# A change to a kernel

A Trainium2 kernel in raw Bass. Each change is traced through the code before it is run; then its result is given, and at the end why.

## The inputs

The reference program's inputs, by name, type and shape:

~~~text
x: float32 [8, 128, 512]
ctx_4096: float32 [8, 128, 512]
pos_BxS2: int32 [8, 128]
mask_BxSxS2_bk0: bool [8, 128, 128]
mask_Bx1x4096_ff1: float32 [8, 1, 512]
mask_BxSxS2_ik0: int32 [8, 128, 128]
L0_xattn_position_bias: float32 [32, 128, 128]
L0_xattn_ln_weight: float32 [512]
L0_xattn_w_q: float32 [4096, 512]
L0_xattn_w_k: float32 [4096, 512]
L0_xattn_w_v: float32 [4096, 512]
L0_xattn_w_out: float32 [512, 4096]
L0_ffn_W_base: float32 [512, 512]
L0_ffn_b_base: float32 [512]
L0_ffn_W_router: float32 [8, 512]
L0_ffn_b_router: float32 [8]
L0_ffn_lora_A: float32 [8, 512, 16]
L0_ffn_lora_B: float32 [8, 16, 512]
L1_xattn_Wq: float32 [64, 128]
L1_xattn_bq: float32 [64]
L1_xattn_Wk: float32 [64, 128]
L1_xattn_bk: float32 [64]
L1_xattn_Wv: float32 [64, 128]
L1_xattn_bv: float32 [64]
L1_xattn_Wo: float32 [128, 64]
L1_xattn_bo: float32 [128]
L1_ffn_weight: int8 [512, 512]
L1_ffn_weight_scales: float16 [512]
L1_ffn_bias: float16 [1, 512]
L2_xattn_Wq: float32 [512, 4096]
L2_xattn_Wk: float32 [512, 1024]
L2_xattn_Wv: float32 [512, 1024]
L2_xattn_Wo: float32 [4096, 512]
L2_ffn_w1: float32 [1376, 512]
L2_ffn_w2: float32 [1376, 512]
L2_ffn_w3: float32 [512, 1376]
L3_xattn_Wq: float32 [512, 4096]
L3_xattn_Wk: float32 [512, 1024]
L3_xattn_Wv: float32 [512, 1024]
L3_xattn_Wo: float32 [4096, 512]
L3_xattn_q_norm_w: float32 [128]
L3_xattn_k_norm_w: float32 [128]
L3_ffn_A_w: float32 [512, 512]
L3_ffn_B_w: float32 [512, 512]
L3_ffn_Wq_w: float32 [16, 512]
L3_ffn_keys: float32 [64, 16]
~~~

## The kernel

This version passes the check below. Parts that the changes do not touch are left out, as marked.

~~~python
import math
from contextlib import ExitStack
import numpy as np
import concourse.bass as bass
from concourse import mybir
F32 = mybir.dt.float32
F32R = mybir.dt.float32r
BF16 = mybir.dt.bfloat16
F16 = mybir.dt.float16
I32 = mybir.dt.int32
I8 = mybir.dt.int8
U8 = mybir.dt.uint8
# ... lines 13 to 15 left out
P = 128
NB = 8
D = 512
DC = D // P
NT = NB * P
BANK = 512
H = 32
HI, LO = 0, 1
# ... lines 24 to 32 left out
class Steps:
    def __init__(self, engine, sem, base=0):
        self.engine, self.sem, self.base, self.n = engine, sem, base, 0
    def mark(self, ins):
        ins.then_inc(self.sem, 1)
        self.n += 1
    def wait(self):
        self.engine.wait_ge(self.sem, self.base + self.n)
class Stage:
    def __init__(self, nc, name):
        self.nc, self.name, self.ctx, self.sems = nc, name, ExitStack(), []
    def sem(self, name):
        s = self.nc.alloc_semaphore(name=f"{self.name}_{name}")
        self.sems.append(s)
        return s
    def sb(self, name, shape, dt=F32):
        return self.ctx.enter_context(self.nc.sbuf_tensor(f"{self.name}_{name}", shape, dt))
    def ps(self, name, shape, dt=F32):
        return self.ctx.enter_context(self.nc.psum_tensor(f"{self.name}_{name}", shape, dt))
    def close(self):
        self.ctx.close()
        self.nc.clear_and_free_semaphores(self.sems)
        self.nc.all_engine_barrier()
def mm3(nc, out, lhs, rhs, first=True, last=True):
    for i, (a, b) in enumerate(PASSES):
        ins = nc.tensor.matmul(out, lhs(a), rhs(b), start=first and i == 0, stop=last and i == 2)
    return ins
class Norm:
    def __init__(self, st, space, name=""):
# ... lines 62 to 65 left out
        self.var_ready, self.rstd_ready = st.sem(name + "var_ready"), st.sem(name + "rstd_ready")
        self.half_set = st.sem(name + "half_set")
# ... lines 68 to 79 left out
    def rstd_on_gpsimd(self, nc, pool):
        pool.wait_ge(self.half_set, 1)
        pool.wait_ge(self.var_ready, 1)
        nc.gpsimd.tensor_tensor(self.rstd, self.var, self.half, ALU.pow).then_inc(self.rstd_ready, 1)
    def apply(self, nc, b, out, x):
        return nc.vector.tensor_scalar(out, x[:, b, :], self.mv[:, b, 0:1], self.rstd[:, b:b + 1],
                                       ALU.subtract, ALU.mult)
class CarriedNorm(Norm):
    def __init__(self, st, space, name, half_set):
        super().__init__(st, space, name)
        self.own, self.half_set = st.sem(name + "own"), half_set
    def take_on_vector(self, nc, b, x):
        nc.vector.bn_stats(self.stats[:, b, :], x[:, b, :]).then_inc(self.own, 1)
    def half_on_vector(self, nc, dve, g):
        bs = slice(4 * g, 4 * g + 4)
        dve.wait_ge(self.own, 8 * g + 4)
        for b in range(4 * g, 4 * g + 4):
            nc.vector.bn_aggr(self.mv[:, b, :], self.stats[:, b, :]).then_inc(self.own, 1)
        dve.wait_ge(self.own, 8 * g + 8)
        nc.vector.tensor_scalar(self.var[:, bs], self.mv[:, bs, 1], 1e-5, None, ALU.add).then_inc(self.var_ready, 1)
    def half_on_gpsimd(self, nc, pool, g):
# ... lines 101 to 103 left out
        nc.gpsimd.tensor_tensor(self.rstd[:, bs], self.var[:, bs], self.half[:, bs], ALU.pow).then_inc(self.rstd_ready, 1)
class TransposedNorm:
    def __init__(self, nc, st, norm, x, ident, h_t, banks, h):
        self.nc, self.x, self.ident, self.h_t, self.h = nc, x, ident, h_t, h
        self.tp = [bank.rearrange("p (c n) -> p c n", c=DC) for bank in banks]
        self.norm = norm
        self.h_ready, self.tp_ready, self.hi_done, self.lo_done = (
# ... lines 111 to 148 stand in the diff
SIZES0 = [8] * 24
SIZES2 = [8] * 8 + [2]
assert sum(SIZES0) + sum(SIZES2) == NF4_BLOCKS
def counted(keys):
    return {key: n + 1 for n, key in enumerate(keys)}
class Rounding:
    SCALE = 2.0 ** 60
    def __init__(self, nc, st, at, flat_in, rounded, first, sizes, early, ring):
        code = np.array(NF4_CODE, np.float32)
        bounds = ((code[:-1] + code[1:]) * np.float32(0.5)).astype(np.float32)
# ... lines 159 to 162 left out
        self.nc, self.flat_in, self.rounded, self.first, self.sizes = nc, flat_in, rounded, first, sizes
# ... lines 164 to 172 left out
        self.loaded = [st.sem("nf_loaded0"), st.sem("nf_loaded1")]
        self.stored = [st.sem("nf_stored0"), st.sem("nf_stored1")]
        self.shifts_set, self.own, self.v_ready, self.t_ready, self.t_used, self.done = (
            st.sem(n) for n in ("nf_shifts_set", "nf_own", "nf_v_ready", "nf_t_ready", "nf_t_used", "nf_done"))
# ... lines 177 to 185 left out
    def load(self, act, p):
        act.dma_start(self.w[:, p % 2, 0:self.width(p)], self.flat_in[:, self.columns(p)]).then_inc(self.loaded[p % 2], 16)
    def store(self, act, p):
        act.wait_ge(self.done, p + 1)
        act.dma_start(self.rounded[:, self.columns(p)], self.acc[:, p % 2, 0:self.width(p)]).then_inc(self.stored[p % 2], 16)
# ... lines 191 to 226 left out
    def on_vector(self, dve, count):
        nc = self.nc
        for p, u in self.units(self.dve_at, count):
            cols, blocks = slice(0, self.width(p)), self.sizes[p]
            w, acc = self.w[:, p % 2, cols], self.acc[:, p % 2, cols]
            w_blocks, acc_blocks = (a.rearrange("p (b i) -> p b i", i=NF4_BLOCK) for a in (w, acc))
            top, inv = self.top[:, p % 2, 0:blocks], self.inv[:, 0:blocks]
            def spread(scales):
                return scales[:, :, None].broadcast_to([P, blocks, NF4_BLOCK])
            if u == 0:
                steps = Steps(dve, self.own, 4 * p)
                dve.wait_ge(self.loaded[p % 2], 16 * (p // 2 + 1))
                if p > 0:
                    dve.wait_ge(self.v_ready, p)
                if p > 1:
                    dve.wait_ge(self.done, p - 1)
                steps.mark(nc.vector.tensor_reduce(top, w_blocks, AX.X, ALU.max, apply_absolute_value=True))
                steps.wait()
                steps.mark(nc.vector.tensor_scalar(inv, top, 0.0, None, ALU.is_equal))
                steps.wait()
                steps.mark(nc.vector.tensor_tensor(inv, inv, top, ALU.add))
                steps.wait()
                steps.mark(nc.vector.reciprocal(inv, inv))
                steps.wait()
            elif u == 1:
                nc.vector.tensor_tensor(w_blocks, w_blocks, spread(inv), ALU.mult).then_inc(self.v_ready, 1)
            elif u == NF4_UNITS - 1:
                dve.wait_ge(self.t_used, 15 * (p + 1))
                nc.vector.tensor_tensor(acc_blocks, acc_blocks, spread(top), ALU.mult).then_inc(self.done, 1)
            else:
                i = u - 2
                m = 15 * p + i
                inner, outer = (ALU.max, ALU.min) if i < self.zero else (ALU.min, ALU.max)
                c, t = self.terms[i][1], self.t[:, m % self.ring, cols]
                dve.wait_ge(self.t_ready, m + 1)
                if i == 0:
                    if p >= 2:
                        dve.wait_ge(self.stored[p % 2], 16 * (p // 2))
                    ins = nc.vector.tensor_scalar(acc, t, c, 0.0, inner, outer)
                else:
                    dve.wait_ge(self.t_used, m)
                    ins = nc.vector.scalar_tensor_tensor(acc, t, c, acc, inner, outer)
                ins.then_inc(self.t_used, 1)
        self.dve_at += count
    def finish(self, act):
        self.store(act, len(self.sizes) - 1)
# ... lines 273 to 278 stand in the diff
    order += [("k", 1), ("q", 1), ("k", 2), ("q", 2)]
    for h in range(H):
        order += [("o", h)]
# ... lines 282 to 293 left out
def bias_tiles():
# ... lines 295 to 297 left out
    for h in range(H):
        order += [("o", h // 2 - 1, b) for b in range(4, NB)] if h == H - 2 else []
        order += [("v", *key) for key in bias_values(h)]
        order += halves("q", h + 2) + halves("k", h + 2) if h + 2 < H else []
# ... lines 302 to 308 stand in the diff
        return nc.alloc_sbuf_tensor_at(f"a0_{name}", shape, dt, offset=free_at + offset)
    v = at(0, "v", [P, 2, NB, 4 * P])
    raw = at(32 * KB, "raw", [P, 4, D])
# ... lines 312 to 328 left out
    place = [112 * KB]
    def next_at(name, shape, dt=F32):
# ... lines 331 to 339 left out
    ptv = st.ps("ptv", [P, 2, BANK])
    ph = [t[:, n, :].rearrange("p (c n) -> p c n", c=DC) for t in (pscore, ptv) for n in range(2)]
    norm = Norm(st, space)
    raw_loaded = [st.sem(f"raw_loaded{n}") for n in range(4)]
    ctx_loaded = [st.sem(f"ctx_loaded{n}") for n in range(DC)]
    bias_loaded = [st.sem("bias_loaded0"), st.sem("bias_loaded1")]
    (x_loaded, ident_loaded, lnw_loaded, mask_loaded, ctx_hi, ctx_lo, split_own, split_done, a_ready, kept, added, bias_ready,
     neg_set, s_ready, s_used, shift_ready, exp_done, inv_ready, norm_done, t_ready, pt_done, o_ready, o_hi, o_taken, own,
     own_norm, ln_ready, ssq_ready, ms_ready, r2_ready, h_ready, hp_ready, h_hi, h_lo) = (st.sem(n) for n in (
# ... lines 349 to 354 stand in the diff
    kept_count = counted([key for key in tiles if key[0] != "o"])
    added_count = counted([key for key in tiles if key[0] == "o"])
    def bank(key):
        return pa[:, (made_count[key] - 1) % BIAS_RING, :]
    with nc.Block() as block:
        @block.sync
        def _(sp):
# ... lines 362 to 365 left out
            for n, key in enumerate(weights):
                if n >= 4:
                    sp.wait_ge(split_done, n - 3)
                sp.dma_start(raw[:, n % 4, :], pieces_in[n, :, :]).then_inc(raw_loaded[n % 4], 16)
                if n < DC:
                    sp.dma_start(ctx_raw[:, n, :], ctxt_in[n * P:(n + 1) * P, :]).then_inc(ctx_loaded[n], 16)
                if n == 3:
                    sp.dma_start(x[:, :, :], x_in.rearrange("b t d -> t b d")).then_inc(x_loaded, 16)
                    sp.dma_start(ident[:, :], ident_in).then_inc(ident_loaded, 16)
                    sp.dma_start(lnw[:, :], lnw_in.rearrange("(o n) -> o n", o=1).broadcast_to([P, D])).then_inc(lnw_loaded, 16)
                    sp.dma_start(words[:, :, :], mask_in.rearrange("b q k -> q b k")).then_inc(mask_loaded, 16)
                    load_bias(0)
# ... lines 378 to 383 stand in the diff
                n = split_count[key] - 1
                kind, i = key
                src = raw[:, n % 4, :]
# ... lines 387 to 390 left out
                elif kind == "v":
# ... lines 392 to 402 left out
                nc.gpsimd.tensor_tensor(dst[:, LO], src, dst[:, HI].bitcast(F32), ALU.subtract).then_inc(split_done, 1)
# ... lines 404 to 412 left out
                                            ALU.add).then_inc(bias_ready, 1)
            def norm_weights(head, t):
                pool.wait_ge(inv_ready, 2 * head + t + 1)
# ... lines 416 to 421 stand in the diff
            norm.rstd_on_gpsimd(nc, pool)
            split(("k", 0))
# ... lines 424 to 441 left out
            for h in range(H):
# ... lines 443 to 449 left out
                    for n in range(h + 5, h + 9):
                        split(("v", n))
# ... lines 452 to 457 stand in the diff
        def _(pe):
            def tile_of(key):
# ... lines 460 to 484 left out
            def transpose_h(b):
                pe.wait_ge(h_ready, b + 1)
# ... lines 487 to 506 left out
            def weigh(head, t):
# ... lines 508 to 512 left out
                ins.then_inc(o_ready, 1)
# ... lines 514 to 555 left out
        def _(act):
# ... lines 557 to 595 left out
            for h in range(H):
# ... lines 597 to 607 left out
                for t in range(2):
                    act.wait_ge(o_ready, 2 * h + t + 1)
                    nc.scalar.activation(ot[:, h % 2, HI, t * BANK:(t + 1) * BANK], ptv[:, t, :], ACT.Copy).then_inc(o_hi, 1)
# ... lines 611 to 620 left out
        def _(dve):
            steps = Steps(dve, own)
            def rest_of_h(b):
                dve.wait_ge(h_hi, b + 1)
                dst = h_t[:, :, :, b * P:(b + 1) * P]
                nc.vector.tensor_tensor(dst[:, LO], ph[b % 4], dst[:, HI].bitcast(F32), ALU.subtract).then_inc(h_lo, 1)
# ... lines 627 to 643 left out
            def rest_of_o(head, t):
                dve.wait_ge(o_hi, 2 * head + t + 1)
                cols = slice(t * BANK, (t + 1) * BANK)
                nc.vector.tensor_tensor(ot[:, head % 2, LO, cols], ptv[:, t, :], ot[:, head % 2, HI, cols].bitcast(F32),
                                        ALU.subtract).then_inc(o_taken, 1)
# ... lines 649 to 659 left out
            for c in range(DC):
                dve.wait_ge(ctx_hi, c + 1)
                nc.vector.tensor_tensor(ctx_t[:, LO, c, :], ctx_raw[:, c, :], ctx_t[:, HI, c, :].bitcast(F32),
                                        ALU.subtract).then_inc(ctx_lo, 1)
            dve.wait_ge(x_loaded, 16)
            norm.stats_on_vector(nc, Steps(dve, own_norm), x)
            dve.wait_ge(norm.rstd_ready, 1)
            for b in range(NB):
                norm.apply(nc, b, hn[:, b, :], x).then_inc(ln_ready, 1)
# ... lines 669 to 675 left out
            for b in range(NB):
                nc.vector.scalar_tensor_tensor(h2[:, b, :], hn[:, b, :], r2[:, b:b + 1], lnw[:, :], ALU.mult, ALU.mult
                                               ).then_inc(h_ready, 1)
# ... lines 679 to 686 left out
            for h in range(H):
# ... lines 688 to 700 left out
                rounding.on_vector(dve, 10 if h % 2 else 13)
                for key in bias_outputs(h):
                    add_output(*key)
                    if key[1] % 2:
                        rounding.on_vector(dve, 1)
# ... lines 706 to 711 stand in the diff
    order = [("k", 0), ("v", 0), ("q", 0), ("q", 1), ("k", 1), ("v", 1), ("q", 2)]
    for h in range(H):
        order += [("o", h)]
# ... lines 715 to 739 left out
def latent_attention_stage(nc, x, ident, ctx_t, h_t, free_at, pieces_in, kq_norm_in, norm, ahead):
    st = Stage(nc, "a3")
    KB = 1024
    def at(offset, name, shape, dt=F32):
        return nc.alloc_sbuf_tensor_at(f"a3_{name}", shape, dt, offset=free_at + offset)
# ... lines 745 to 754 left out
    raw = at(108 * KB, "raw", [P, 4, D])
# ... lines 756 to 758 left out
    place = [126 * KB]
# ... lines 760 to 772 left out
    raw_loaded = [st.sem(f"raw_loaded{n}") for n in range(4)]
    (kqw_loaded, const_set, kw_ready, split_own, split_done, a_ready, kv_copied, kept, q_hi, kt_hi, taken, squared, ss_ready, folded, qsc_ready,
     ks_own, ks_ready, krs_ready, kn_ready, s_ready, shift_ready, exp_done, inv_ready, norm_done, t_ready, pt_done,
     o_ready, o_hi, o_taken, own, own_norm, h_ready, hp_ready, h_hi, h_lo) = (st.sem(n) for n in (
# ... lines 777 to 779 left out
    weights, tiles = latent_weights(), latent_tiles()
    split_count = counted(weights)
    made_count = counted(tiles)
# ... lines 783 to 790 left out
    with nc.Block() as block:
        @block.sync
        def _(sp):
            for n, key in enumerate(weights):
                if n >= 4:
                    sp.wait_ge(split_done, n - 3)
                sp.dma_start(raw[:, n % 4, :], pieces_in[n, :, :]).then_inc(raw_loaded[n % 4], 16)
# ... lines 798 to 1292 left out
def rope_attention_stage(nc, x, ident, ctx_t, h_t, where, pieces_in, mask_in, pos_in, iota_in, tables_in, int8_in, nf4, ahead):
    st = Stage(nc, "a2")
    KB = 1024
    def at(offset, name, shape, dt=F32):
        return nc.alloc_sbuf_tensor_at(f"a2_{name}", shape, dt, offset=offset)
    ctx_at, ht_at, free_at = where
# ... lines 1299 to 1304 left out
    raw = at(free_at + 80 * KB, "raw", [P, 4, D])
# ... lines 1306 to 1320 left out
    place = [free_at + 112 * KB]
    def next_at(name, shape, dt=F32):
# ... lines 1323 to 1349 left out
    norm, norm3 = Norm(st, space), Norm(st, space3, "n3_")
    (f_loaded, f_w_ready, f_q_ready, f_tp_ready, f_qt_ready, f_acc_ready, y32_ready, y16_ready, x_added, v_hi) = (
        st.sem(n) for n in "f_loaded f_w_ready f_q_ready f_tp_ready f_qt_ready f_acc_ready y32_ready y16_ready x_added v_hi".split())
# ... lines 1353 to 1359 left out
    weights, tiles = rope_weights(), rope_tiles()
    split_count = counted(weights)
    made_count = counted(tiles)
# ... lines 1363 to 1365 left out
    turned = [key for key in weights if key[0] in "kq"]
    def bank(key):
        return pa[:, (made_count[key] - 1) % ROPE_RING, :]
    def side(step):
        return (3, 1, 2) if step < 10 else (2, 1, 2)
    with nc.Block() as block:
# ... lines 1372 to 1690 left out
        def _(dve):
# ... lines 1692 to 1765 left out
            dve.wait_ge(norm3.rstd_ready, 1)
# ... lines 1767 to 1785 left out
            nc.vector.tensor_tensor(pair[:, LO, :, :, :], tab[:, :, :, :], pair[:, HI, :, :, :].bitcast(F32),
                                    ALU.subtract).then_inc(pair_ready, 1)
            for c in range(DC):
                nc.vector.tensor_scalar(hot[:, c, :], pos[:, :], iota[:, c:c + 1], None, ALU.is_equal).then_inc(hot_ready, 1)
            dve.wait_ge(norm.rstd_ready, 1)
            for b in range(NB):
                norm.apply(nc, b, hn[:, b, :], x).then_inc(h_ready, 1)
# ... lines 1793 to 1814 left out
            for h in range(H):
# ... lines 1816 to 1827 left out
                rounding.on_vector(dve, side(h)[1])
# ... lines 1829 to 1832 left out
                rounding.on_vector(dve, side(h)[2])
            for key in rope_outputs(H):
                add_output(*key)
# ... lines 1836 to 1879 stand in the diff
            sp.wait_ge(ctx_stored, 16)
        @block.gpsimd
        def _(pool):
# ... lines 1883 to 1924 stand in the diff
            for t in range(2):
                act.wait_ge(tr_ready, t + 1)
                nc.scalar.activation(gated[:, HI, 4 * t:4 * t + 4, :].rearrange("p b n -> p (b n)"), p_tr[:, t, :],
# ... lines 1928 to 1948 stand in the diff
                steps.mark(nc.vector.tensor_tensor(cum[:, :, e:e + 1], cum[:, :, e - 1:e], zs[:, :, e:e + 1], ALU.add))
            dve.wait_ge(ranked, E0)
# ... lines 1951 to 1959 stand in the diff
            steps.mark(nc.vector.tensor_tensor(sup[:, :, :], ranks, count[:, :, None].broadcast_to([P, NB, E0]), ALU.is_equal))
            steps.mark(nc.vector.reciprocal(rcount[:, :], count[:, :]))
            steps.wait()
            steps.mark(nc.vector.tensor_tensor(sup[:, :, :], sup[:, :, :], cum[:, :, :], ALU.mult))
            steps.wait()
            steps.mark(nc.vector.reduce_sum(tau[:, :], sup[:, :, :], AX.X))
            steps.wait()
            steps.mark(nc.vector.scalar_tensor_tensor(tau[:, :], tau[:, :], -1.0, rcount[:, :], ALU.add, ALU.mult))
            steps.wait()
            steps.mark(nc.vector.tensor_tensor(z[:, :, :], z[:, :, :], tau[:, :, None].broadcast_to([P, NB, E0]), ALU.subtract))
            steps.wait()
            steps.mark(nc.vector.tensor_scalar(z[:, :, :], z[:, :, :], 0.0, None, ALU.max))
            steps.wait()
            dve.wait_ge(side_used, NB)
# ... lines 1974 to 1996 stand in the diff
PH = 8
DH = DK // PH
# ... lines 1999 to 2021 left out
def patch_attention_stage(nc, x, ident, ctx_in, mask_in, wqk_in, wv_in, wo_in, bqk_in, rows_in, bv_in, bo_in, norm):
    st = Stage(nc, "a1")
    base_at = nc.sbuf_base
    place = [base_at]
    def at(offset, name, shape, dt=F32):
        return nc.alloc_sbuf_tensor_at(f"a1_{name}", shape, dt, offset=offset)
    def next_at(name, shape, dt=F32):
# ... lines 2029 to 2066 left out
    ctx_loaded = [st.sem("ctx_loaded0"), st.sem("ctx_loaded1")]
    (proj_loaded, small_loaded, mask_loaded, w_hi, w_split, own, own_norm, h_ready, hp_hi, hp_lo, cp_hi, cp_lo, gone_set, gone_own, kd_zero, kd_done,
     kd_first, vp_zero, ones_set, pj_ready, pj_used, hb_ready, s_ready, s_used, exp_done, t_ready, ep_done, pv_ready, sums_kept, spread_done,
     o_kept, o_done, g_ready, g_hi, g_lo, x_done, x_added, y_done) = (st.sem(n) for n in (
# ... lines 2071 to 2078 left out
    made_count = counted(tiles)
# ... lines 2080 to 2085 left out
    def side(b):
# ... lines 2087 to 2092 left out
        add = gone[rows(i), None, :].broadcast_to([ROWS, 2, D]).rearrange("p t (s n) -> p t s n", n=P)
        return engine.tensor_tensor(dst, src, add, ALU.add)
    with nc.Block() as block:
# ... lines 2096 to 2213 left out
            def transposes(n):
                pe.wait_ge(exp_done, n + 1)
                for t in range(2):
                    if n > 0:
                        pe.wait_ge(ep_done, 2 * n + t - 1)
                    for i in range(4):
                        ins = nc.tensor.transpose(ptr[:, t, i * P:(i + 1) * P], e[:, n % 2, 4 * t + i, :], ident[:, :])
                    ins.then_inc(t_ready, 1)
# ... lines 2222 to 2344 left out
        def _(dve):
# ... lines 2346 to 2412 left out
            def apply(b):
                if b >= 4:
                    dve.wait_ge(hp_lo, b - 3)
                norm.apply(nc, b, hn[:, b % 4, :], x).then_inc(h_ready, 1)
# ... lines 2417 to 2476 left out
def ffn2_stage(nc, x, ident, h_t, rounded, ctx_t, ctx_kept, norm, ahead):
    st = Stage(nc, "f2")
# ... lines 2479 to 2488 left out
    norm_h = st.sb("norm_h", [P, NB, D])
# ... lines 2490 to 2492 left out
    turned = [t.rearrange("p (c n) -> p c n", c=DC) for t in (pg[:, 1, 0, :], pg[:, 1, 1, :], pd[:, 0, :], pd[:, 1, :])]
    loaded = [st.sem("loaded0"), st.sem("loaded1")]
# ... lines 2495 to 2510 left out
    with nc.Block() as block:
# ... lines 2512 to 2625 left out
        def _(dve):
# ... lines 2627 to 2644 left out
            def low(n, half):
                k = 2 * n + half
                dve.wait_ge(a_hi, k + 1)
                nc.vector.tensor_tensor(a[:, n % 4, LO, part(half)], a32[:, half, :],
                                        a[:, n % 4, HI, part(half)].bitcast(F32), ALU.subtract).then_inc(a_lo, 1)
# ... lines 2650 to 2695 left out
def ffn3_stage(nc, x, ident, h_t, a_in, b_in, router_in, keys_in, carried):
    st = Stage(nc, "f3")
    raw = st.sb("raw", [P, 2, DC, D])
# ... lines 2699 to 2715 left out
    ps_ = st.ps("ps", [P, BANK])
# ... lines 2717 to 2720 left out
     exp_done, z_ready, z_used, tr_ready, tr_hi, tr_used, o_ready, x_done) = (st.sem(n) for n in (
         "small_loaded", "a_loaded", "b_loaded", "own", "small_split", "a_split", "b_split", "q_ready", "q_hi", "q_lo",
         "s_ready", "shift_ready", "exp_done", "z_ready", "z_used", "tr_ready", "tr_hi", "tr_used", "o_ready", "x_done"))
    norm = TransposedNorm(nc, st, carried, x, ident, h_t, [t[:, n, :] for t in (pz, ptr) for n in range(2)],
                          st.sb("norm_h", [P, NB, D]))
    with nc.Block() as block:
# ... lines 2727 to 2744 left out
        def _(pe):
# ... lines 2746 to 2758 left out
            def low(b):
                if b >= 2:
                    pe.wait_ge(z_used, b - 1)
                for c in range(DC):
                    ins = mm3(nc, pz[:, b % 2, :], lambda p: h_t[:, p, c, b * P:(b + 1) * P],
                              lambda p: wa[:, p, c, :], c == 0, c == DC - 1)
                ins.then_inc(z_ready, 1)
# ... lines 2766 to 2802 left out
        def _(dve):
# ... lines 2804 to 2809 left out
            nc.vector.tensor_tensor(router[:, LO, :, :], raw_r[:, :, :], router[:, HI, :, :].bitcast(F32),
                                    ALU.subtract).then_inc(small_split, 1)
            nc.vector.tensor_tensor(keys[:, LO, :], raw_k[:, :], keys[:, HI, :].bitcast(F32), ALU.subtract).then_inc(small_split, 1)
            for half in range(2):
                dve.wait_ge(q_hi, half + 1)
                cols = slice(half * BANK, (half + 1) * BANK)
                nc.vector.tensor_tensor(q[:, LO, cols], pq[0:RD3, :], q[:, HI, cols].bitcast(F32), ALU.subtract).then_inc(q_lo, 1)
# ... lines 2817 to 2846 left out
            def gated(b):
                dve.wait_ge(z_ready, b + 1)
                if b >= 2:
                    dve.wait_ge(tr_ready, b - 1)
# ... lines 2851 to 2855 left out
            for b in range(NB):
                dve.wait_ge(tr_hi, b + 1)
                nc.vector.tensor_tensor(zt[:, b % 2, LO, :, :].rearrange("p c t -> p (c t)"), ptr[:, b % 2, :],
                                        zt[:, b % 2, HI, :, :].rearrange("p c t -> p (c t)").bitcast(F32),
                                        ALU.subtract).then_inc(tr_used, 1)
                if b + 2 < NB:
                    gated(b + 2)
                dve.wait_ge(o_ready, b + 1)
# ... lines 2864 to 2866 left out
def store_stage(nc, x, out):
    st = Stage(nc, "store")
    stored = st.sem("stored")
# ... lines 2870 to 2891 left out
def program(nc, ins, out):
    rounded = nc.dram_tensor("nf4_rounded", (P, NF4_BLOCKS * NF4_BLOCK), F32, kind="Internal").ap()
    rounded_rows = rounded.rearrange("p n -> (p n)").rearrange("(r c) -> r c", c=D)
    ctx_kept = nc.dram_tensor("ctx_kept", (P, 2 * DC * NT), F32, kind="Internal").ap()
    with ExitStack() as ctx:
        def sb(name, shape, dt=F32):
            return ctx.enter_context(nc.sbuf_tensor(name, shape, dt))
        x = sb("x", [P, NB, D])
        ident = sb("ident", [P, P])
        carry = Stage(nc, "carry")
        carry_space, half_set = sb("carry_space", [P, 11 * NB]), carry.sem("half_was_set")
        norms = {n: CarriedNorm(carry, carry_space, f"{n}_", half_set) for n in ("f0", "a1", "f2", "a3", "f3")}
        ctx_at = nc.sbuf_base
        ctx_t = sb("ctx_t", [P, 2, DC, NT], F32R)
# ... lines 2906 to 2914 stand in the diff
        with nc.sbuf_tensor("h_t1", [P, 2, DC, NT], F32R) as h_t:
            rope_attention_stage(nc, x, ident, ctx_t, h_t, (ctx_at, ht_at, free_at), ins["a2_w"], ins["mask_i"], ins["pos"],
                                 ins["iota"], ins["rope"],
                                 (ins["f1_w"], ins["f1_scale"], ins["f1_bias"]), (ins["nf4"], rounded, sum(SIZES0), SIZES2, True, 4), norms["f2"])
            ffn2_stage(nc, x, ident, h_t, rounded_rows, ctx_t, ctx_kept, norms["f2"], norms["a3"])
            latent_attention_stage(nc, x, ident, ctx_t, h_t, free_at, ins["a3_w"], ins["a3_norm"], norms["a3"], norms["f3"])
            ffn3_stage(nc, x, ident, h_t, ins["f3_a"], ins["f3_b"], ins["f3_router"], ins["f3_keys"], norms["f3"])
        store_stage(nc, x, out)
        carry.close()
def host_layout(i):
# ... lines 2925 to 2935 left out
    nf4 = np.concatenate([i[f"L2_ffn_w{n}"].reshape(-1) for n in (1, 2, 3)]).reshape(P, -1)
# ... lines 2937 to 2961 left out
    arrays, ins = {}, {}
    for name, a in host_layout({k: np.asarray(v) for k, v in inputs.items()}).items():
        arrays[f"in_{name}"] = np.ascontiguousarray(a)
        ins[name] = nc.dram_tensor(f"in_{name}", a.shape, mybir.dt.from_np(a.dtype), kind="ExternalInput").ap()
# ... lines 2966 to 2968 left out
~~~

## The check

Each version is built for the chip and then run in the instruction-level simulator with its race detector on. The run must end, and the outputs must be finite and agree with the reference within bounds. A version can fail by a data race, a semaphore race, a deadlock, NaN or inf, wrong values, a read of memory that it has not written, or a refusal by the build. The simulator fills memory that was never written with NaN and refuses most reads of bytes that still belong to an earlier tile.

## Change 1, to the kernel above

~~~diff
--- before.py
+++ after.py
@@ -111,38 +111,44 @@
             st.sem(n) for n in ("h_ready", "tp_ready", "hi_done", "lo_done"))
     def on_gpsimd(self, pool):
         self.norm.half_on_gpsimd(self.nc, pool, 1)
+    def start_on_vector(self, dve):
+        dve.wait_ge(self.norm.rstd_ready, 1)
+        self.norm.apply(self.nc, 0, self.h[:, 0, :], self.x).then_inc(self.h_ready, 1)
+        self.norm.take_on_vector(self.nc, NB - 1, self.x)
+        self.norm.half_on_vector(self.nc, dve, 1)
+    def applied(self, dve, b):
+        if b == 4:
+            dve.wait_ge(self.norm.rstd_ready, 2)
+        self.norm.apply(self.nc, b, self.h[:, b, :], self.x).then_inc(self.h_ready, 1)
+    def low(self, dve, b):
+        dve.wait_ge(self.hi_done, b + 1)
+        self.nc.vector.tensor_tensor(self.h_t[:, LO, :, b * P:(b + 1) * P], self.tp[b % len(self.tp)],
+                                     self.h_t[:, HI, :, b * P:(b + 1) * P].bitcast(F32), ALU.subtract).then_inc(self.lo_done, 1)
     def on_vector(self, dve):
-        nc, x, h, norm = self.nc, self.x, self.h, self.norm
-        def low(b):
-            dve.wait_ge(self.hi_done, b + 1)
-            nc.vector.tensor_tensor(self.h_t[:, LO, :, b * P:(b + 1) * P], self.tp[b % 4],
-                                    self.h_t[:, HI, :, b * P:(b + 1) * P].bitcast(F32), ALU.subtract).then_inc(self.lo_done, 1)
-        dve.wait_ge(norm.rstd_ready, 1)
-        norm.apply(nc, 0, h[:, 0, :], x).then_inc(self.h_ready, 1)
-        norm.take_on_vector(nc, NB - 1, x)
-        norm.half_on_vector(nc, dve, 1)
+        self.start_on_vector(dve)
         for b in range(1, NB):
-            if b == 4:
-                dve.wait_ge(norm.rstd_ready, 2)
-            norm.apply(nc, b, h[:, b, :], x).then_inc(self.h_ready, 1)
+            self.applied(dve, b)
             if b >= 3:
-                low(b - 3)
+                self.low(dve, b - 3)
         for b in range(NB - 3, NB):
-            low(b)
+            self.low(dve, b)
         dve.wait_ge(self.lo_done, NB)
+    def transposes(self, pe, b):
+        n = len(self.tp)
+        pe.wait_ge(self.h_ready, b + 1)
+        if b >= n:
+            pe.wait_ge(self.lo_done, b - n + 1)
+        for c in range(DC):
+            ins = self.nc.tensor.transpose(self.tp[b % n][:, c, :], self.h[:, b, c * P:(c + 1) * P], self.ident[:, :])
+        ins.then_inc(self.tp_ready, 1)
     def on_tensor(self, pe):
         for b in range(NB):
-            pe.wait_ge(self.h_ready, b + 1)
-            if b >= 4:
-                pe.wait_ge(self.lo_done, b - 3)
-            for c in range(DC):
-                ins = self.nc.tensor.transpose(self.tp[b % 4][:, c, :], self.h[:, b, c * P:(c + 1) * P], self.ident[:, :])
-            ins.then_inc(self.tp_ready, 1)
+            self.transposes(pe, b)
         pe.wait_ge(self.lo_done, NB)
     def on_scalar(self, act):
         for b in range(NB):
             act.wait_ge(self.tp_ready, b + 1)
-            self.nc.scalar.activation(self.h_t[:, HI, :, b * P:(b + 1) * P], self.tp[b % 4], ACT.Copy
+            self.nc.scalar.activation(self.h_t[:, HI, :, b * P:(b + 1) * P], self.tp[b % len(self.tp)], ACT.Copy
                                       ).then_inc(self.hi_done, 1)
 NF4_BLOCKS = 3 * NH2 * D // (P * NF4_BLOCK)
 NF4_UNITS = 18
@@ -273,6 +279,7 @@
         for slot in range(2):
             act.wait_ge(self.stored[slot], 16 * ((len(self.sizes) + 1 - slot) // 2))
 BIAS_RING = 4
+E0, R0 = 8, 16
 QUADS = H // 4
 def bias_weights():
     order = [("v", n) for n in range(4)] + [("k", 0), ("q", 0)] + [("v", n) for n in range(4, 8)]
@@ -302,7 +309,7 @@
         order += [("o", *key) for key in bias_outputs(h)]
     return order
 def bias_attention_stage(nc, x, ident, ctx_t, h_t, free_at, x_in, ident_in, ctxt_in, pieces_in, mask_in, bias_in, lnw_in,
-                         nf4, ahead):
+                         nf4, ahead, base_in, side_in):
     st = Stage(nc, "a0")
     KB = 1024
     def at(offset, name, shape, dt=F32):
@@ -349,6 +356,9 @@
          "x_loaded ident_loaded lnw_loaded mask_loaded ctx_hi ctx_lo split_own split_done a_ready kept added bias_ready "
          "neg_set s_ready s_used shift_ready exp_done inv_ready norm_done t_ready pt_done o_ready o_hi o_taken own "
          "own_norm ln_ready ssq_ready ms_ready r2_ready h_ready hp_ready h_hi h_lo").split())
+    f0, f0_sems = ffn0_prefetch(nc, st, free_at)
+    side_loaded, base_loaded, side_hi, base_hi, low_done = (f0_sems[n] for n in (
+        "side_loaded", "base_loaded", "side_hi", "base_hi", "low_done"))
     weights, tiles = bias_weights(), bias_tiles()
     split_count = counted(weights)
     made_count = counted(tiles)
@@ -378,6 +388,9 @@
                     load_bias(1)
                 if key[0] == "o" and key[1] + 2 < H:
                     load_bias(key[1] + 2)
+            sp.wait_ge(a_ready, made_count["v", QUADS - 1, NB - 1])
+            sp.dma_start(f0["raw_side"][:, :, :], side_in.rearrange("(c p) n -> p c n", p=P)).then_inc(side_loaded, 16)
+            sp.dma_start(f0["raw"][:, :, :], base_in.rearrange("(c p) n -> p c n", p=P)).then_inc(base_loaded, 16)
         @block.gpsimd
         def _(pool):
             def split(key):
@@ -416,6 +429,23 @@
                 bs = slice(4 * t, 4 * t + 4)
                 nc.gpsimd.tensor_tensor(prob[:, bs, :], prob[:, bs, :], inv[:, bs, None].broadcast_to([P, 4, P]),
                                         ALU.mult).then_inc(norm_done, 1)
+            def prefetch_side():
+                pool.wait_ge(a_ready, made_count["v", QUADS - 1, NB - 1])
+                pool.wait_ge(side_loaded, 16)
+                nc.gpsimd.tensor_scalar(f0["side"][:, HI, :, :], f0["raw_side"][:, :, :], 1.0, 0.0, ALU.mult, ALU.add
+                                        ).then_inc(side_hi, 1)
+                pool.wait_ge(side_hi, 1)
+                nc.gpsimd.tensor_tensor(f0["side"][:, LO, :, :], f0["raw_side"][:, :, :], f0["side"][:, HI, :, :].bitcast(F32),
+                                        ALU.subtract).then_inc(low_done, 1)
+            def prefetch_base(c):
+                if c == 0:
+                    pool.wait_ge(o_ready, 2 * (H - 4))
+                    pool.wait_ge(base_loaded, 16)
+                nc.gpsimd.tensor_scalar(f0["base"][:, HI, c, :], f0["raw"][:, c, :], 1.0, 0.0, ALU.mult, ALU.add
+                                        ).then_inc(base_hi, 1)
+                pool.wait_ge(base_hi, c + 1)
+                nc.gpsimd.tensor_tensor(f0["base"][:, LO, c, :], f0["raw"][:, c, :], f0["base"][:, HI, c, :].bitcast(F32),
+                                        ALU.subtract).then_inc(low_done, 1)
             norm.set_half(nc)
             for n in range(4):
                 split(("v", n))
@@ -452,6 +482,15 @@
                 if h + 3 < H:
                     split(("q", h + 3))
                     split(("k", h + 3))
+                if h == H - 4:
+                    prefetch_side()
+                elif h == H - 3:
+                    prefetch_base(0)
+                    prefetch_base(1)
+                elif h == H - 2:
+                    prefetch_base(2)
+                    prefetch_base(3)
+            pool.wait_ge(low_done, 1 + DC)
             ahead.set_half(nc)
             ahead.half_on_gpsimd(nc, pool, 0)
         @block.tensor
@@ -706,6 +745,7 @@
             rounding.on_vector(dve, NF4_UNITS * len(rounding.sizes))
             dve.wait_ge(added, added_count["o", H // 2 - 1, NB - 1])
     st.close()
+    return f0
 LATENT_RING = 4
 KV_HEADS = 8
 def latent_weights():
@@ -1836,44 +1876,48 @@
             rounding.on_vector(dve, NF4_UNITS * len(rounding.sizes))
             dve.wait_ge(a_taken, taken_count["o", H // 2 - 1, NB - 1])
     st.close()
-E0, R0 = 8, 16
-def ffn0_stage(nc, x, ident, h_t, base_in, side_in, lora_b_in, b_base_in, b_router_in, ctx_t, ctx_kept, carried, ahead):
+def ffn0_prefetch(nc, st, free_at):
+    KB = 1024
+    SIDE = E0 * R0 + E0
+    def at(offset, name, shape, dt=F32):
+        return nc.alloc_sbuf_tensor_at(f"f0_{name}", shape, dt, offset=free_at + offset)
+    w = dict(base=at(0, "base", [P, 2, DC, D], F32R), raw=at(48 * KB, "raw", [P, DC, D]),
+             raw_side=at(56 * KB, "raw_side", [P, DC, SIDE]), side=at(60 * KB, "side", [P, 2, DC, SIDE], F32R))
+    sems = {n: st.sem("f0_" + n) for n in ("side_loaded", "base_loaded", "side_hi", "base_hi", "low_done")}
+    return w, sems
+def ffn0_stage(nc, x, ident, h_t, free_at, weights, lora_b_in, b_base_in, b_router_in, ctx_t, ctx_kept, carried, ahead):
     st = Stage(nc, "f0")
+    KB = 1024
     SIDE = E0 * R0 + E0
-    raw = st.sb("raw", [P, DC, D])
-    base = st.sb("base", [P, 2, DC, D], F32R)
-    raw_side = st.sb("raw_side", [P, DC, SIDE])
-    side = st.sb("side", [P, 2, DC, SIDE], F32R)
-    raw_b = st.sb("raw_b", [P, D])
-    lora_b = st.sb("lora_b", [P, 2, D], F32R)
-    b_base = st.sb("b_base", [P, D])
-    b_router = st.sb("b_router", [P, E0])
-    low = st.sb("low", [P, NB, E0 * R0])
-    z = st.sb("z", [P, NB, E0])
-    zs = st.sb("zs", [P, NB, E0])
-    cum = st.sb("cum", [P, NB, E0])
-    rank = st.sb("rank", [P, E0])
-    sup = st.sb("sup", [P, NB, E0])
-    count = st.sb("count", [P, NB])
-    tau = st.sb("tau", [P, NB])
-    rcount = st.sb("rcount", [P, NB])
-    gated = st.sb("gated", [P, 2, NB, P], F32R)
+    base, side = weights["base"], weights["side"]
+    def at(offset, name, shape, dt=F32):
+        return nc.alloc_sbuf_tensor_at(f"f0_{name}", shape, dt, offset=free_at + offset)
+    raw_b = at(16 * KB, "raw_b", [P, D])
+    lora_b = at(18 * KB, "lora_b", [P, 2, D], F32R)
+    b_base = at(22 * KB, "b_base", [P, D])
+    low = at(24 * KB, "low", [P, NB, E0 * R0])
+    place = [28 * KB]
+    def small(name, shape):
+        place[0] += int(np.prod(shape[1:])) * 4
+        return at(place[0] - int(np.prod(shape[1:])) * 4, name, shape)
+    b_router = small("b_router", [P, E0])
+    z, zs, cum, sup = (small(n, [P, NB, E0]) for n in ("z", "zs", "cum", "sup"))
+    rank, count, tau, rcount = (small(n, [P, NB]) for n in ("rank", "count", "tau", "rcount"))
+    gated = at(32 * KB, "gated", [P, 2, NB, P], F32R)
+    p_out = st.ps("p_out", [P, 4, BANK])
+    p_tr = st.ps("p_tr", [P, 2, BANK])
     p_side = st.ps("p_side", [P, 2, BANK])
-    p_tr = st.ps("p_tr", [P, 2, BANK])
-    p_out = st.ps("p_out", [P, 2, BANK])
-    (loaded, loaded_side, side_split, base_split, side_ready, side_used, own, gate_ready, tr_ready, tr_hi, tr_lo,
-     out_ready, out_used, ranked, ctx_stored) = (st.sem(n) for n in (
-         "loaded", "loaded_side", "side_split", "base_split", "side_ready", "side_used", "own", "gate_ready",
-         "tr_ready", "tr_hi", "tr_lo", "out_ready", "out_used", "ranked", "ctx_stored"))
-    norm = TransposedNorm(nc, st, carried, x, ident, h_t, [t[:, n, :] for t in (p_side, p_tr) for n in range(2)],
-                          st.sb("norm_h", [P, NB, D]))
+    (loaded_side, loaded, lora_split, side_ready, side_used, own, gate_ready,
+     tr_ready, tr_hi, tr_lo, out_ready, out_used, ranked, sorted_own, ctx_stored) = (st.sem(n) for n in (
+         "loaded_side", "loaded", "lora_split", "side_ready", "side_used", "own", "gate_ready",
+         "tr_ready", "tr_hi", "tr_lo", "out_ready", "out_used", "ranked", "sorted_own", "ctx_stored"))
+    norm = TransposedNorm(nc, st, carried, x, ident, h_t, [p_out[:, n, :] for n in range(4)],
+                          at(64 * KB, "norm_h", [P, NB, D]))
     with nc.Block() as block:
         @block.sync
         def _(sp):
-            sp.dma_start(raw_side[:, :, :], side_in.rearrange("(c p) n -> p c n", p=P)).then_inc(loaded_side, 16)
             sp.dma_start(b_router[:, :], b_router_in.rearrange("(o n) -> o n", o=1).broadcast_to([P, E0])
                          ).then_inc(loaded_side, 16)
-            sp.dma_start(raw[:, :, :], base_in.rearrange("(c p) n -> p c n", p=P)).then_inc(loaded, 16)
             sp.dma_start(raw_b[:, :], lora_b_in).then_inc(loaded, 16)
             sp.dma_start(b_base[:, :], b_base_in.rearrange("(o n) -> o n", o=1).broadcast_to([P, D])).then_inc(loaded, 16)
             sp.dma_start(ctx_kept, ctx_t[:, :, :, :].rearrange("p i c t -> p (i c t)").bitcast(F32)).then_inc(ctx_stored, 16)
@@ -1883,42 +1927,55 @@
             norm.on_gpsimd(pool)
             for e in range(E0):
                 nc.gpsimd.memset(rank[:, e:e + 1], float(e + 1)).then_inc(ranked, 1)
-            pool.wait_ge(loaded, 48)
+            pool.wait_ge(loaded, 32)
             pool.wait_ge(norm.h_ready, NB)
-            nc.gpsimd.tensor_scalar(base[:, HI, :, :], raw[:, :, :], 1.0, 0.0, ALU.mult, ALU.add).then_inc(base_split, 1)
-            nc.gpsimd.tensor_scalar(lora_b[:, HI, :], raw_b[:, :], 1.0, 0.0, ALU.mult, ALU.add).then_inc(base_split, 1)
-            pool.wait_ge(base_split, 2)
-            nc.gpsimd.tensor_tensor(base[:, LO, :, :], raw[:, :, :], base[:, HI, :, :].bitcast(F32),
-                                    ALU.subtract).then_inc(base_split, 1)
+            nc.gpsimd.tensor_scalar(lora_b[:, HI, :], raw_b[:, :], 1.0, 0.0, ALU.mult, ALU.add).then_inc(lora_split, 1)
+            pool.wait_ge(lora_split, 1)
             nc.gpsimd.tensor_tensor(lora_b[:, LO, :], raw_b[:, :], lora_b[:, HI, :].bitcast(F32),
-                                    ALU.subtract).then_inc(base_split, 1)
+                                    ALU.subtract).then_inc(lora_split, 1)
             ahead.half_on_gpsimd(nc, pool, 0)
         @block.tensor
         def _(pe):
-            norm.on_tensor(pe)
-            pe.wait_ge(side_split, 1)
-            for b in range(NB):
+            def side_products(b):
+                pe.wait_ge(norm.lo_done, b + 1)
                 if b >= 2:
                     pe.wait_ge(side_used, b - 1)
                 for c in range(DC):
                     ins = mm3(nc, p_side[:, b % 2, 0:SIDE], lambda p: h_t[:, p, c, b * P:(b + 1) * P],
                               lambda p: side[:, p, c, :], c == 0, c == DC - 1)
                 ins.then_inc(side_ready, 1)
-            pe.wait_ge(base_split, 4)
+            def base_products(b):
+                if b >= 4:
+                    pe.wait_ge(out_used, b - 3)
+                for c in range(DC):
+                    mm3(nc, p_out[:, b % 4, :], lambda p: h_t[:, p, c, b * P:(b + 1) * P],
+                        lambda p: base[:, p, c, :], c == 0, False)
+            def turned(t):
+                for i in range(4):
+                    ins = nc.tensor.transpose(p_tr[:, t, i * P:(i + 1) * P], low[:, 4 * t + i, :], ident[:, :])
+                ins.then_inc(tr_ready, 1)
+            def lora_products(b):
+                pe.wait_ge(tr_lo, b // 4 + 1)
+                ins = mm3(nc, p_out[:, b % 4, :], lambda p: gated[:, p, b, :], lambda p: lora_b[:, p, :], False, True)
+                ins.then_inc(out_ready, 1)
+            for b in range(4):
+                norm.transposes(pe, b)
+            for b in range(4, NB):
+                norm.transposes(pe, b)
+                side_products(b - 4)
+            for b in range(4, NB):
+                side_products(b)
+            for b in range(3):
+                base_products(b)
+            pe.wait_ge(gate_ready, 1)
+            turned(0)
+            turned(1)
+            base_products(3)
+            pe.wait_ge(lora_split, 2)
             for b in range(NB):
-                if b >= 2:
-                    pe.wait_ge(out_used, b - 1)
-                for c in range(DC):
-                    mm3(nc, p_out[:, b % 2, :], lambda p: h_t[:, p, c, b * P:(b + 1) * P],
-                        lambda p: base[:, p, c, :], c == 0, False)
-                if b % 4 == 0:
-                    pe.wait_ge(gate_ready, 1)
-                    for i in range(4):
-                        ins = nc.tensor.transpose(p_tr[:, b // 4, i * P:(i + 1) * P], low[:, b + i, :], ident[:, :])
-                    ins.then_inc(tr_ready, 1)
-                    pe.wait_ge(tr_lo, b // 4 + 1)
-                ins = mm3(nc, p_out[:, b % 2, :], lambda p: gated[:, p, b, :], lambda p: lora_b[:, p, :], False, True)
-                ins.then_inc(out_ready, 1)
+                if b >= 4:
+                    base_products(b)
+                lora_products(b)
         @block.scalar
         def _(act):
             norm.on_scalar(act)
@@ -1928,21 +1985,28 @@
                                      ACT.Copy).then_inc(tr_hi, 1)
         @block.vector
         def _(dve):
-            norm.on_vector(dve)
             steps = Steps(dve, own)
-            dve.wait_ge(loaded_side, 32)
-            steps.mark(nc.vector.tensor_copy(side[:, HI, :, :], raw_side[:, :, :]))
-            steps.wait()
-            nc.vector.tensor_tensor(side[:, LO, :, :], raw_side[:, :, :], side[:, HI, :, :].bitcast(F32),
-                                    ALU.subtract).then_inc(side_split, 1)
-            for b in range(NB):
+            def logits(b):
+                if b == 0:
+                    dve.wait_ge(loaded_side, 16)
                 dve.wait_ge(side_ready, b + 1)
                 steps.mark(nc.vector.tensor_tensor(z[:, b, :], p_side[:, b % 2, E0 * R0:SIDE], b_router[:, :], ALU.add))
                 nc.vector.tensor_copy(low[:, b, :], p_side[:, b % 2, 0:E0 * R0]).then_inc(side_used, 1)
-            steps.wait()
-            for b in range(NB):
-                steps.mark(nc.vector.max(zs[:, b, :], z[:, b, :]))
-            steps.wait()
+                dve.wait_ge(own, b + 1)
+                nc.vector.max(zs[:, b, :], z[:, b, :]).then_inc(sorted_own, 1)
+            norm.start_on_vector(dve)
+            for b in range(1, NB):
+                norm.applied(dve, b)
+                if b >= 3:
+                    norm.low(dve, b - 3)
+                if b >= 5:
+                    logits(b - 5)
+            for b in range(NB - 3, NB):
+                norm.low(dve, b)
+                logits(b - 2)
+            logits(NB - 2)
+            logits(NB - 1)
+            dve.wait_ge(sorted_own, NB)
             steps.mark(nc.vector.tensor_copy(cum[:, :, 0:1], zs[:, :, 0:1]))
             for e in range(1, E0):
                 steps.wait()
@@ -1951,9 +2015,7 @@
             ranks = rank[:, None, :].broadcast_to([P, NB, E0])
             steps.mark(nc.vector.tensor_tensor(sup[:, :, :], zs[:, :, :], ranks, ALU.mult))
             steps.wait()
-            steps.mark(nc.vector.tensor_scalar(sup[:, :, :], sup[:, :, :], 1.0, None, ALU.add))
-            steps.wait()
-            steps.mark(nc.vector.tensor_tensor(sup[:, :, :], sup[:, :, :], cum[:, :, :], ALU.is_gt))
+            steps.mark(nc.vector.scalar_tensor_tensor(sup[:, :, :], sup[:, :, :], 1.0, cum[:, :, :], ALU.add, ALU.is_gt))
             steps.wait()
             steps.mark(nc.vector.reduce_sum(count[:, :], sup[:, :, :], AX.X))
             steps.wait()
@@ -1974,23 +2036,23 @@
             lowr = low[:, :, :].rearrange("p b (e r) -> p (b e) r", r=R0)
             gate = z[:, :, :].rearrange("p b e -> p (b e)")[:, :, None].broadcast_to([P, NB * E0, R0])
             nc.vector.tensor_tensor(lowr, lowr, gate, ALU.mult).then_inc(gate_ready, 1)
-            dve.wait_ge(loaded, 48)
-            for b in range(NB):
-                steps.mark(nc.vector.tensor_tensor(x[:, b, :], x[:, b, :], b_base[:, :], ALU.add))
+            dve.wait_ge(loaded, 32)
             for t in range(2):
                 dve.wait_ge(tr_hi, t + 1)
                 dst = gated[:, LO, 4 * t:4 * t + 4, :].rearrange("p b n -> p (b n)")
                 hi = gated[:, HI, 4 * t:4 * t + 4, :].rearrange("p b n -> p (b n)")
                 nc.vector.tensor_tensor(dst, p_tr[:, t, :], hi.bitcast(F32), ALU.subtract).then_inc(tr_lo, 1)
-                steps.wait()
                 for b in range(4 * t, 4 * t + 4):
-                    dve.wait_ge(out_ready, b + 1)
-                    nc.vector.tensor_tensor(x[:, b, :], p_out[:, b % 2, :], x[:, b, :], ALU.add).then_inc(out_used, 1)
-                    if b > 0:
-                        dve.wait_ge(out_used, b)
-                        ahead.take_on_vector(nc, b - 1, x)
-                    if b == 4:
-                        ahead.half_on_vector(nc, dve, 0)
+                    steps.mark(nc.vector.tensor_tensor(x[:, b, :], x[:, b, :], b_base[:, :], ALU.add))
+            steps.wait()
+            for b in range(NB):
+                dve.wait_ge(out_ready, b + 1)
+                nc.vector.tensor_tensor(x[:, b, :], p_out[:, b % 4, :], x[:, b, :], ALU.add).then_inc(out_used, 1)
+                if b > 0:
+                    dve.wait_ge(out_used, b)
+                    ahead.take_on_vector(nc, b - 1, x)
+                if b == 4:
+                    ahead.half_on_vector(nc, dve, 0)
             dve.wait_ge(out_used, NB)
     st.close()
 DK = 64
@@ -2906,9 +2968,11 @@
         ht_at = nc.sbuf_base
         free_at = ht_at + 2 * DC * NT * 4
         with nc.sbuf_tensor("h_t0", [P, 2, DC, NT], F32R) as h_t:
-            bias_attention_stage(nc, x, ident, ctx_t, h_t, free_at, ins["x"], ins["ident"], ins["ctxt"], ins["a0_w"],
-                                 ins["mask_bool"], ins["pos_bias"], ins["ln_w"], (ins["nf4"], rounded, 0, SIZES0, True, 6), norms["f0"])
-            ffn0_stage(nc, x, ident, h_t, ins["w_base"], ins["f0_side"], ins["lora_b"], ins["b_base"], ins["b_router"],
+            f0_weights = bias_attention_stage(
+                                 nc, x, ident, ctx_t, h_t, free_at, ins["x"], ins["ident"], ins["ctxt"], ins["a0_w"],
+                                 ins["mask_bool"], ins["pos_bias"], ins["ln_w"], (ins["nf4"], rounded, 0, SIZES0, True, 6), norms["f0"],
+                                 ins["w_base"], ins["f0_side"])
+            ffn0_stage(nc, x, ident, h_t, free_at, f0_weights, ins["lora_b"], ins["b_base"], ins["b_router"],
                        ctx_t, ctx_kept, norms["f0"], norms["a1"])
         patch_attention_stage(nc, x, ident, ins["ctx"], ins["mask_f"], ins["a1_wqk"], ins["a1_wv"], ins["a1_wo"],
                               ins["a1_bqk"], ins["a1_rows"], ins["a1_bv"], ins["a1_bo"], norms["a1"])
~~~

### Trace

1. The diff, in order.
 - `TransposedNorm` is split into methods, with `b % 4` becoming `b % len(self.tp)`.
 - `E0, R0` move up.
 - `bias_attention_stage` takes `base_in, side_in` and calls `ffn0_prefetch` (`raw`, `raw_side`, `side`, `base`, five semaphores).
 - SP gains two DMAs after an `a_ready` wait.
 - GpSimd gains `prefetch_side` at h=28, `prefetch_base` at h=29 and 30, and a `low_done` wait.
 - `ffn0_stage` gets a fixed SBUF layout, 4 banks of `p_out`, 2 of `p_tr`, 2 of `p_side`, and a reordered PE and VectorE program with `sorted_own`.
 - Its `is_gt` becomes a fused `scalar_tensor_tensor`.
 - The `b_base` adds move into the `t` loop.
 - The call sites pass `f0_weights`.

2. Norm methods: `len(self.tp)` is 4 in f0 and f3 (f3 lists two banks each of `pz` and `ptr`). For b=4 the PE waits `lo_done` ≥ 1, as `b - 3` gave; for b=7 it waits 4. `on_vector` still applies 0, takes block 7's stats and calls `half_on_vector`, then runs blocks 1 to 7. The refactor keeps the old order.

3. `base` against `v`. `base=at(0, ..., [P, 2, DC, D])` is 2·4·512·4 = 16384 bytes, 0 to 16 KB. `v = at(0, "v", [P, 2, NB, 4 * P])` is 32 KB, so `base` covers its first index 0. Could heads 28 to 31 still read there? `QUADS` is 8. If the first index is quad parity, quad 7 sits at 16 to 32 KB, and quad 6 (heads 24 to 27) is finished at `o_ready` ≥ 56, which `prefetch_base(0)` awaits: `2 * (H - 4)` = 56. `weigh` gives two increments per head, all from the PE. The indexing of `v` is left out, but the wait fits that reading.

4. DMAs into `raw` (48 to 56 KB) and `raw_side` (56 KB, 4·136·4 = 2176 bytes) wait for the last v tile's `a_ready`. That count frees v weights; which a0 buffer lies at 48 to 64 KB is left out. `side_loaded` and `base_loaded` each receive one DMA of 16, so each wait is satisfied only by the whole transfer. `prefetch_side` waits for it, then for `side_hi` before reading HI back. `prefetch_base(c)` waits `base_hi` ≥ c+1. Final `low_done` is 1+4 = 5, which equals `1 + DC`. All operands are SBUF, so GpSimd may use them.

5. Deadlock among the new waits? The SP waits come last in its program. GpSimd at h=29 needs head 27's `o_ready`; the exact position of `norm_weights` is left out, though head 27 precedes h=29 by two rounds. Nothing printed closes a cycle.

6. The new layout in bytes, relative to `free_at`:
 - `base` 0 to 16384; `raw_b` 16384 to 18432; `lora_b` 18432 to 22528; `b_base` 22528 to 24576; `low` 24576 to 28672.
 - smalls from 28672: 32 + 4·256 + 4·32 = 1184 bytes, ending at 29856.
 - `gated` 32768 to 40960.
 - `side=at(60 * KB, "side", [P, 2, DC, SIDE], F32R)`: SIDE = 8·16+8 = 136, so 2·4·136·4 = 4352 bytes, 61440 to 65792.
 - `norm_h` is `at(64 * KB, "norm_h", [P, NB, D])`, 65536 to 81920.
 The two intersect in 65536 to 65792, which is 256 bytes or 64 floats.

7. Which elements are shared? `side` holds 1088 floats per partition. The last 64 are 1024 to 1087. LO begins at 544, and its c=3 row begins at 544+408 = 952. The shared part is therefore `side[:, LO, 3, 72:136]`: LoRA columns 72 to 127 and all eight router columns. On the other side it is `norm_h[:, 0, 0:64]`.

8. Who writes last before the read? GpSimd writes `side` LO in a0 at h=28; `st.close()` ends that stage with an all-engine barrier. In f0, `start_on_vector` runs `norm.apply(nc, 0, h[:, 0, :], x)`, writing normalised values over those 64 floats. Nothing in f0 rewrites `side`. Then `side_products(0)` waits `lo_done` ≥ 1, which follows `hi_done`, `tp_ready` and `h_ready` of block 0. The overwrite is thus ordered before every read, so this pair is no race, and the bytes are initialised and finite. `mm3` multiplies by `side[:, LO, c, :]` in one of its passes (the split uses HI and LO on both operands; `PASSES` itself is left out). In place of tiny residuals, 128 rows of c=3 contribute values of order one. With normalised h, each affected logit gains an error on the order of ten, on all eight blocks.

9. Does it reach the output? `z` takes `p_side[..., 128:136]`, feeds the sort, `tau` and the gate, and the gate scales `low`, whose columns 72 to 127 are also wrong. These pass through `lora_products` into `x`. Nothing masks the error.

10. PSUM and PE order: 4+2+2 = 8 banks. S2 (`side_products(2)`) needs `side_used` 1 from `logits(0)` at b=5; T6 needs `lo_done` 3 from `low(2)` at b=5. S4 needs `side_used` 3 and `lo_done` 5, met by `logits(2)` and `low(4)` at b=7. S7 follows `low(7)`, so every norm bank is drained before `base_products(0)` starts. `base_products(4)` waits `out_used` 1; `base_products(7)` waits 4. Groups in different banks keep their own written-bits, as the Trainium skill's PSUM page states for `first_mm` clearing one bank.

11. VectorE: `logits(b)` marks `own` to b+1 and waits for it before `max`. `sorted_own` 8 precedes `cum`. `side_used` ≥ 8 precedes the gate multiply on `low`. The fused add and `is_gt` computes (zs·rank + 1) > cum, as before. `steps.wait()` precedes the `x` adds. `loaded` = 32 matches the two remaining DMAs, and `loaded_side` = 16 matches the one.

12. In a0 the same 256 bytes of `side` past 64 KB are written at h=28. Whether an a0 buffer in use lies there is left out; if so, a race or damage would appear earlier. That is possible, not shown.

13. Forecast: the `side`/`norm_h` overlap is certain on every schedule, ordered and finite, and corrupts the router logits. Wrong values are expected, with an a0 race at 64 KB as the alternative.

Verdict before the run: it gives wrong values (chance of passing: 5 in 100).

### Result

The version read memory that it had not written, or went out of bounds.

~~~text
RuntimeError: Attempt to read data for sbuf tensor a0_wo_53 (id: 15) accessed memory that's potentially conflicting with
  - f0_side_86 (line 1883, 
~~~

## Trying a fix

Step 12 left this open: the message, cut after its first entry, names reader `a0_wo_53` and `f0_side_86`, whose line 1883 is the allocating `return`. Likely `a0_wo` starts at 64 KB. Moving `side` to 59 KB clears that line and step 6's `norm_h` overlap; moving `norm_h` would not.

~~~diff
--- before.py
+++ after.py
@@ -1883,5 +1883,5 @@
         return nc.alloc_sbuf_tensor_at(f"f0_{name}", shape, dt, offset=free_at + offset)
     w = dict(base=at(0, "base", [P, 2, DC, D], F32R), raw=at(48 * KB, "raw", [P, DC, D]),
-             raw_side=at(56 * KB, "raw_side", [P, DC, SIDE]), side=at(60 * KB, "side", [P, 2, DC, SIDE], F32R))
+             raw_side=at(56 * KB, "raw_side", [P, DC, SIDE]), side=at(59 * KB, "side", [P, 2, DC, SIDE], F32R))
     sems = {n: st.sem("f0_" + n) for n in ("side_loaded", "base_loaded", "side_hi", "base_hi", "low_done")}
     return w, sems
~~~

`raw_side` ends at 57344 + 2176 = 59520, below the new start 60416, and `side` ends at 60416 + 4352 = 64768, below 65536. Both overlaps close. The main risk is the left-out a0 layout: 48 to 64 KB is likely the v weights, which the `a_ready` wait frees, but another buffer there, or a conflict in the cut part of the message, would fail next. The waits and counts stay as traced, so a pass is likely. Chance of passing: 87 in 100.

The patched version passed the check.

The run confirms that the 59 KB start clears the refusal; the patched version was not run on a chip. It cures the fault: `side` shares bytes neither with `norm_h` nor with the bytes of `a0_wo` that the check refused. The start of `a0_wo` at 64 KB and the v weights at 48 to 64 KB were guesses at left-out lines, marked as likely. Nothing of the change is given up.

## Why change 1 failed

The rule comes from the message and the check's description: most reads of bytes that another tensor has taken are refused. Here the read was of `a0_wo` and the other tensor was `f0_side`. The patch moves `side` from 61440 to 65792 down to 60416 to 64768 and changes nothing else, so the refused bytes lay in 64768 to 65792. Before the change no `f0_side` existed during a0, and f0's `st.sb` buffers were placed apart by the allocator.

A chip would be harmed, by the code alone: `norm.apply` overwrites the end of `side` before `side_products(0)` reads it. For `wo`, harm is likely as well. Neither was run on a chip.

The trace in hindsight. Steps 6 and 7 reached the faulty line with the right bytes. Step 8's "this pair is no race, and the bytes are initialised and finite" holds for that pair. Step 13 went wrong in what it drew from it, namely that wrong values would be the first thing reported. The check also refuses reads by a tensor whose bytes another tensor has taken. `side` and `norm_h` are separate tensors, and `side_products(0)` reads `side` after `norm_h` was written there, so the printed lines alone pointed to a refused read even without `wo`. The run stopped earlier, so no run showed that second refusal.

Step 12 named an a0 buffer past 64 KB only as a possibility and called its result "a race or damage". That place agrees with the report, and it comes before f0 starts. The offset of `wo` is not printed, so that pair could not be fixed beforehand. Step 13 expected wrong values first and did not list a refused read at all.

Step 8's "on the order of ten" rests on no printed weights.

To carry over. When buffers get fixed offsets, add up each one's end in bytes against the next start in every stage where it lives. Under this checker, a read of bytes that another tensor has taken can be refused before values are compared, even where waits order the overwrite before the read.
